# A change to a kernel

A Trainium2 kernel in raw Bass. Each change is traced through the code before it is run; then its result is given, and at the end why.

## The inputs

The reference program's inputs, by name, type and shape:

~~~text
x: float32 [50000, 128]
src: int32 [25000]
dst: int32 [25000]
edge_attr_128: float32 [25000, 128]
edge_type_8: int32 [25000]
edge_weight: float32 [25000]
L0_gnn_w1a: float32 [128, 64]
L0_gnn_b1a: float32 [64]
L0_gnn_w1b: float32 [64, 64]
L0_gnn_b1b: float32 [64]
L0_gnn_w2a: float32 [64, 256]
L0_gnn_b2a: float32 [256]
L0_gnn_w2b: float32 [256, 256]
L0_gnn_b2b: float32 [256]
L0_gnn_wl: float32 [256, 128]
L0_gnn_bl: float32 [128]
L1_gnn_bases: float32 [4, 128, 128]
L1_gnn_w_comp: float32 [8, 4]
L2_gnn_W: float32 [128, 128]
L2_gnn_bias: float32 [128]
L3_gnn_W: float32 [3, 128, 128]
L3_gnn_att_src: float32 [3, 128]
L3_gnn_att_dst: float32 [3, 128]
L3_gnn_W_e: float32 [3, 128, 128]
L3_gnn_att_edge: float32 [3, 128]
L3_gnn_bias: float32 [3, 128]
L3_gnn_ln_gamma: float32 [3, 128]
L3_gnn_ln_beta: float32 [3, 128]
~~~

## The kernel

This version passes the check below. Parts that the changes do not touch are left out, as marked.

~~~python
from contextlib import ExitStack
import numpy as np
import concourse.bass as bass
from concourse import mybir
F32 = mybir.dt.float32
I32 = mybir.dt.int32
BF16 = mybir.dt.bfloat16
ALU = mybir.AluOpType
ACT = mybir.ActivationFunctionType
AXX = mybir.AxisListType.X
N = 50000
E = 25000
D = 128
H = 64
CE = 127
G4 = 4
# ... lines 17 to 20 left out
GN = 128 * G4
DG = -(-N // GN)
NPAD = DG * GN
# ... lines 24 to 40 left out
def wait(eng, sem, value):
    if not isinstance(value, int) or value > 0:
        eng.wait_ge(sem, value)
# ... lines 44 to 61 left out
class Net:
# ... lines 63 to 65 left out
    def scope(self, phase):
        ctx = ExitStack()
        nc = self.nc
        def sb(name, shape, dt=F32):
            return ctx.enter_context(nc.sbuf_tensor(f"{phase}_{name}", shape, dt))
        def ps(name, shape=(128, 512)):
            return ctx.enter_context(nc.psum_tensor(f"{phase}_{name}", list(shape), F32))
# ... lines 73 to 80 left out
        return ctx, sb, ps, sem
    def allocate(self, ctx):
        nc = self.nc
        self.begun = ctx.enter_context(nc.semaphore("begun"))
        def sb(name, shape, dt=F32):
            return ctx.enter_context(nc.sbuf_tensor(name, shape, dt))
        def dram(name, rows, width, dt=F32):
            return nc.dram_tensor(name, (rows, width), dt, kind="Internal").ap()
        self.ident = sb("ident", [128, 128])
# ... lines 90 to 96 left out
        self.row_i = sb("row_i", [128, CHUNKS], I32)
        self.row4_i = sb("row4_i", [128, CHUNKS], I32)
        self.zero_id = sb("zero_id", [128, CHUNKS], I32)
        self.ty = sb("ty", [128, CHUNKS]); self.wcol = sb("wcol", [128, CHUNKS]); self.wcomp = sb("wcomp", [128, 8, 4])
        self.coef = sb("coef", [128, 4, CHUNKS])
        self.deg = sb("deg", [128, CHUNKS, 4])
        self.dis = sb("dis", [128, CHUNKS])
        self.att_s = sb("att_s", [128, CHUNKS, 3])
        self.w_edge = sb("w_edge", [128, CHUNKS])
        self.w_self = sb("w_self", [128, CHUNKS])
        self.end = sb("end", [ROWP, 256])
        self.notend = sb("notend", [ROWP, 256])
        self.startneg = sb("startneg", [ROWP, 256])
        self.preneg = sb("preneg", [ROWP, 256])
        self.open = sb("open", [ROWP, 256])
# ... lines 112 to 120 stand in the diff
        self.wg = sb("wg", [D, D])
        self.bg = sb("bg", [128, D])
        self.wx = sb("wx", [D, 3, XW])
        self.cx = sb("cx", [128, 3, XW])
        self.bet = sb("bet", [128, D]); self.wgam = sb("wgam", [D, D]); self.mean_col = sb("mean_col", [D, 1])
        self.cxt = sb("cxt", [D, 3]); self.ca = sb("ca", [128, 3])
        self.goes = sb("goes", [ROWP, 256]); self.pre = sb("pre", [ROWP, 256]); self.flag_goes = sb("flag_goes", [1, ROWP])
        self.eps = sb("eps", [128, 1])
        self.ve = sb("ve", [D, 3])
        self.t2 = dram("t_h1", SLOTS + NPAD, H)
        self.t3 = dram("t_x1", SLOTS + NPAD, D)
        self.t4 = dram("t_x2", SLOTS + 128, D)
        self.th = [dram(f"t_gat{l}", SLOTS + NPAD, XW) for l in range(3)]
        self.x3 = dram("t_x3", SLOTS + NPAD, D)
# ... lines 135 to 149 left out
    def phase_weights(self):
        nc, a = self.nc, self.a
        ctx, sb, ps, sem = self.scope("wt")
        with ctx:
            w2b = sb("w2b", [D, 2, 2 * D]); wl = sb("wl", [D, 2, D]); b2b = sb("b2b", [D, 2])
            w2bt = sb("w2bt", [D, 4, D]); wgr = sb("wgr", [D, D])
            asr = sb("asr", [128, 3, D]); adr = sb("adr", [128, 3, D]); aer = sb("aer", [128, 3, D])
            we = sb("we", [D, 3, D]); prod = sb("prod", [D, 3, 3, D]); wraw = sb("wraw", [D, 3, D])
            bl = sb("bl", [128, 3, D]); begin = sb("begin", [1, 1]); gcol = sb("gcol", [D, 3]); mean = sb("mean", [128, 3, 3]); bcol = sb("bcol", [D, 2]); spread = sb("spread", [D, 4, D])
            ones = sb("ones", [128, 128])
            p_t = ps("p_t"); p_w = ps("p_w"); p_b = ps("p_b"); p_c = ps("p_c"); p_x = ps("p_x")
            loaded, ready, folded, turned, kept, made = (
                sem("loaded"), sem("ready"), sem("folded"), sem("turned"), sem("kept"), sem("made"))
            zeroed, stored, centred, columns = sem("zeroed"), sem("stored"), sem("centred"), sem("columns")
            row = lambda v: v.rearrange("(o n) -> o n", o=1).to_broadcast([128, v.shape[0]])
# ... lines 165 to 174 stand in the diff
                (self.bases[:], a["L1_gnn_bases"].rearrange("b i o -> i b o")),
                (wgr[:], a["L2_gnn_W"]), (self.bg[:], row(a["L2_gnn_bias"])),
                (wraw[:], a["L3_gnn_W"].rearrange("l i o -> i l o")),
                (we[:], a["L3_gnn_W_e"].rearrange("l i o -> i l o")),
                (asr[:], rows3(a["L3_gnn_att_src"])), (adr[:], rows3(a["L3_gnn_att_dst"])),
                (aer[:], rows3(a["L3_gnn_att_edge"])), (bl[:], rows3(a["L3_gnn_bias"])),
                (gcol[:], a["L3_gnn_ln_gamma"].rearrange("l i -> i l")),
                (bcol[:], a["L3_gnn_ln_beta"][0:2, :].rearrange("l i -> i l")),
                (self.bet[:], row(a["L3_gnn_ln_beta"][2, :])),
            ]
            block = ctx.enter_context(nc.Block())
            @block.sync
            def _(sp):
                with nc.allow_non_contiguous_dma(reason="columns of biases, once"):
                    for dst, src in loads:
                        sp.dma_start(dst, src).then_inc(loaded, 16)
                sp.wait_ge(zeroed, 1)
                sp.dma_start(self.t4[SLOTS:SLOTS + 128, :], spread[:, 3, :]).then_inc(stored, 16)
                sp.wait_ge(loaded, 16 * len(loads))
                sp.wait_ge(stored, 16)
            @block.gpsimd
            def _(pool):
                nc.gpsimd.memset(self.ident[:], 0.0).then_inc(ready, 1)
                nc.gpsimd.memset(ones[:], 1.0).then_inc(ready, 1)
                nc.gpsimd.memset(self.eps[:], EPS).then_inc(ready, 1)
                nc.gpsimd.memset(spread[:, 3, :], 0.0).then_inc(zeroed, 1)
                nc.gpsimd.memset(begin[:], 0.0).then_inc(self.begun, 1)
                pool.wait_ge(ready, 3)
                nc.gpsimd.affine_select(out=self.ident[:], in_=self.ident[:], compare_op=ALU.not_equal,
                                        fill=1.0, base=0, pattern=[[-1, 128]],
                                        channel_multiplier=1).then_inc(ready, 1)
                nc.gpsimd.iota(self.iota[:], pattern=[[1, 128]], base=0, channel_multiplier=0,
# ... lines 207 to 212 stand in the diff
                    nc.vector.tensor_tensor(prod[:, n], w[:], v[:], ALU.mult).then_inc(folded, 1)
                nc.vector.memset(self.wx[:], 0.0).then_inc(folded, 1)
                nc.vector.memset(self.cx[:], 0.0).then_inc(folded, 1)
                dve.wait_ge(folded, 5)
                nc.vector.tensor_copy(self.wx[:, :, 0:D], wraw[:]).then_inc(folded, 1)
                nc.vector.tensor_reduce(self.wx[:, :, D], prod[:, 0], AXX, ALU.add).then_inc(folded, 1)
                nc.vector.tensor_reduce(self.wx[:, :, D + 2], prod[:, 1], AXX, ALU.add).then_inc(folded, 1)
                nc.vector.tensor_reduce(self.ve[:], prod[:, 2], AXX, ALU.add).then_inc(folded, 1)
                for n, c in enumerate((b2b[:, 0:1], b2b[:, 1:2], bcol[:, 0:1], bcol[:, 1:2])):
                    if n == 3:
                        dve.wait_ge(stored, 16)
                    nc.vector.tensor_scalar(spread[:, n], ones[:], c, None, ALU.mult).then_inc(folded, 1)
                dve.wait_ge(turned, 1)
                nc.vector.tensor_copy(w2bt[:].rearrange("p a b -> p (a b)"), p_t[:]).then_inc(kept, 1)
                nc.vector.tensor_copy(self.wg[:], p_b[:, 0:D]).then_inc(kept, 1)
                nc.vector.memset(self.mean_col[:], 1.0 / D).then_inc(kept, 1)
                nc.vector.tensor_scalar(self.wgam[:], self.ident[:], -1.0 / D, gcol[:, 2:3], ALU.add, ALU.mult).then_inc(kept, 1)
# ... lines 230 to 232 left out
                nc.vector.tensor_copy(self.cx[:, 1:3, :], p_c[:, 0:2 * XW].rearrange("p (a b) -> p a b", a=2)).then_inc(kept, 1)
# ... lines 234 to 252 left out
                nc.vector.tensor_copy(self.cxt[:], p_x[:, 0:3 * D].rearrange("p (l f) -> p l f", l=3)[:, :, 0]).then_inc(kept, 1)
            @block.tensor
            def _(pe):
                pe.wait_ge(loaded, 16 * len(loads))
                pe.wait_ge(ready, 5)
                for t in range(2):
                    for k in range(2):
                        n = 2 * t + k
                        nc.tensor.transpose(p_t[:, n * D:(n + 1) * D], w2b[:, t, k * D:(k + 1) * D], self.ident[:])
                nc.tensor.transpose(p_b[:, 0:D], wgr[:], self.ident[:]).then_inc(turned, 1)
# ... lines 263 to 270 left out
                for l in (1, 2):
                    last = nc.tensor.matmul(p_c[:, (l - 1) * XW:l * XW], spread[:, 1 + l, :], self.wx[:, l, :],
# ... lines 273 to 275 left out
                for l in range(3):
                    last = nc.tensor.transpose(p_x[:, l * D:(l + 1) * D], self.cx[:, l, 0:D], self.ident[:])
                last.then_inc(columns, 1)
    def phase_segments(self):
        nc, a = self.nc, self.a
        ctx, sb, ps, sem = self.scope("sg")
        whole = E // RE
        rest = E - whole * RE
        with ctx:
# ... lines 285 to 293 left out
            p = [ps(f"p{i}") for i in range(7)]
# ... lines 295 to 404 left out
            def _(pe):
                pe.wait_ge(rows_done, 1)
                idp = self.ident[0:ROWP, 0:ROWP]
# ... lines 408 to 509 left out
        else:
            chain.last()
            return nc.vector.reciprocal(inv, inv)
    def norm_shift(self, mv, rs, nb):
        return self.nc.vector.scalar_tensor_tensor(out=nb, in0=mv[:, :, 0], scalar=-1.0, in1=rs,
                                                   op0=ALU.mult, op1=ALU.mult)
    def norm_apply(self, out, rows, rs, nb, tiles=range(G4)):
        for j in tiles:
            last = self.nc.scalar.activation(out[:, j, :], rows[:, j, :], ACT.Identity,
                                             bias=nb[:, j:j + 1], scale=rs[:, j:j + 1])
        return last
    def each(self, row):
        return row.rearrange("p (o f) -> p o f", o=1).to_broadcast([128, G4, row.shape[1]])
    def phase_dense(self):
        nc, a = self.nc, self.a
# ... lines 525 to 531 stand in the diff
            st = sb("st", [128, G4, 6]); st2 = sb("st2", [128, G4, 6])
# ... lines 533 to 539 stand in the diff
            names = ("pe_xt", "act_xt", "pe_a", "act_a", "pe_b", "act_b", "pe_h1", "dve_h1", "pe_c", "act_c",
                     "pe_o", "dve_r", "dve_inv", "act_rs", "dve_nb", "act_x1", "dve_v", "dve_inv2", "act_rs2",
                     "dve_nb2", "act_x3", "pe_x3t", "act_x3t", "pe_h0", "dve_h0", "link1", "link2", "cleared")
            s = {n: sem(n) for n in names}
            last_rows = (N - (DG - 1) * GN) // G4
            block = ctx.enter_context(nc.Block())
            @block.sync
            def _(sp):
                sp.wait_ge(s["cleared"], 1)
                def step(k, u):
                    i = UN * k + u
                    if live(k, u, 0, DG):
                        wait(sp, s["dve_r"], i - UN + 1)
                        if isinstance(i, int) and i == DG - 1:
                            sp.dma_start(x[0:last_rows, u], a["x"][(DG - 1) * GN:N, :].rearrange("(p j) f -> p j f", j=G4)).then_inc(arrived[u], 16)
                        else:
                            t = a["x"][0:(DG - 1) * GN, :].rearrange("(g p j) f -> g p j f", p=128, j=G4)
                            sp.dma_start(x[:, u], t[bass.ds(i, 1)].rearrange("g p j f -> p (g j) f")).then_inc(arrived[u], 16)
                    for lag, done, table, rows, sems in ((2, "dve_h1", self.t2, h1, out2), (5, "act_x1", self.t3, x1, out3),
                                                         (7, "act_x3", self.x3, x3, outx), (9, "dve_h0", self.th[0], h0, outh)):
                        if live(k, u, lag, DG):
                            w = (u - lag) % 2
                            sp.wait_ge(s[done], i - lag + 1)
                            sp.dma_start(self.nodes(table, k, u, lag), rows[:, w]).then_inc(sems[w], 16)
                steps(sp, DG, 9, step, 3)
                for o in (out2, out3, outx, outh):
                    self.all_stored(sp, o, DG)
            @block.gpsimd
            def _(pool):
                nc.gpsimd.memset(x[:].rearrange("p a b c -> p (a b c)"), 0.0).then_inc(s["cleared"], 1)
                self.slot_gathers(pool, sb, sem)
            @block.tensor
            def _(pe):
                def step(k, u):
                    i = UN * k + u
# ... lines 575 to 581 stand in the diff
                                    m = nc.tensor.matmul(p_o[:, j * D:(j + 1) * D], hh[:, u % 2, t, j * D:(j + 1) * D],
# ... lines 583 to 596 stand in the diff
                        for j in range(G4):
                            m = nc.tensor.transpose(p_x[:, j * D:(j + 1) * D], x[:, u, j, :], self.ident[:])
                        m.then_inc(s["pe_xt"], 1)
# ... lines 600 to 614 stand in the diff
                        for j in range(G4):
                            m = nc.tensor.transpose(p_x[:, j * D:(j + 1) * D], x3[:, (u - 7) % 2, j, :], self.ident[:])
                        m.then_inc(s["pe_x3t"], 1)
                    folded((2, 3))
                    if live(k, u, 7, DG):
                        pe.wait_ge(s["act_x3t"], i - 6)
                        wait(pe, s["dve_h0"], i - 7)
                        self.gat_rows(x3t, p_h, 0).then_inc(s["pe_h0"], 1)
                steps(pe, DG, 7, step, 3)
            @block.scalar
            def _(act):
                def step(k, u):
# ... lines 627 to 641 stand in the diff
                        nc.scalar.activation(xt[:], p_x[:], ACT.Copy).then_inc(s["act_xt"], 1)
                    if live(k, u, 4, DG):
                        w = (u - 4) % UN
                        act.wait_ge(s["dve_nb"], i - 3)
                        self.stored(act, out3, k, u, 4)
                        wait(act, s["dve_v"], i - 5)
                        self.norm_apply(x1[:, w % 2], r[:, w % 2], rs[:, w, 0], nb[:, w]).then_inc(s["act_x1"], 1)
                    rectify(0)
# ... lines 650 to 656 stand in the diff
                        wait(act, s["pe_h0"], i - 7)
                        nc.scalar.activation(x3t[:], p_x[:], ACT.Copy).then_inc(s["act_x3t"], 1)
                    if live(k, u, 6, DG):
                        w = (u - 6) % UN
                        act.wait_ge(s["dve_nb2"], i - 5)
                        self.stored(act, outx, k, u, 6)
                        wait(act, s["pe_x3t"], i - 7)
                        self.norm_apply(x3[:, w % 2], v[:, w % 2], rs2[:, w], nb2[:, w]).then_inc(s["act_x3"], 1)
                    if live(k, u, 3, DG):
                        w = (u - 3) % UN
                        act.wait_ge(s["dve_inv"], i - 2)
                        nc.scalar.activation(rs[:, w], inv[:, w], ACT.Sqrt).then_inc(s["act_rs"], 1)
                    if live(k, u, 5, DG):
                        w = (u - 5) % UN
# ... lines 671 to 674 left out
            def _(dve):
                link1 = Chain(dve, s["link1"], 7)
                link2 = Chain(dve, s["link2"], 3)
                def step(k, u):
# ... lines 679 to 705 left out
                    if live(k, u, 3, DG):
# ... lines 707 to 709 left out
                        nc.vector.tensor_tensor(r[:, w3 % 2].rearrange("p a b -> p (a b)"), p_o[:],
# ... lines 711 to 720 left out
                    stats1(0)
                    if live(k, u, 5, DG):
                        link2.group(i - 5)
                        dve.wait_ge(s["act_x1"], i - 4)
                        wait(dve, s["act_x3"], i - 6)
                        for j in range(G4):
                            m = nc.vector.scalar_tensor_tensor(out=v[:, w5 % 2, j, :], in0=x1[:, w5 % 2, j, :], scalar=rs[:, w5, 1, j:j + 1],
                                                               in1=self.bg[:], op0=ALU.mult, op1=ALU.add)
                        m.then_inc(s["dve_v"], 1)
                    stats1(1)
                    if live(k, u, 6, DG):
                        w = (u - 6) % UN
                        dve.wait_ge(s["act_rs2"], i - 5)
                        self.norm_shift(mv2[:, w], rs2[:, w], nb2[:, w]).then_inc(s["dve_nb2"], 1)
# ... lines 735 to 741 stand in the diff
                    stats2(1)
                    stats2(2)
                    stats2(3)
                steps(dve, DG, 8, step, 3)
    def select_group(self, m, k, u, lag, weight=None, tiles=range(G4)):
        nc = self.nc
        c0 = (UN * k + u - lag) * G4
        if weight is None:
            q = self.q[:, bass.ds(c0, G4)].rearrange("p (c o) -> p c o", o=1).to_broadcast([128, G4, 128])
            return nc.vector.tensor_tensor(m, self.each(self.iota[:]), q, ALU.is_equal)
        for j in tiles:
            last = nc.vector.tensor_scalar(m[:, j, :], self.iota[:], self.q[:, bass.ds(c0 + j, 1)],
                                           weight[:, bass.ds(c0 + j, 1)], ALU.is_equal, ALU.mult)
        return last
# ... lines 756 to 764 left out
    def ring_gather(self, nc, pool, sb, sem, idx, table, width, ring, arrived, summed, count=AG):
# ... lines 766 to 788 left out
    def phase_gin1(self):
        nc, a = self.nc, self.a
        ctx, sb, ps, sem = self.scope("g1")
# ... lines 792 to 794 left out
        with ctx:
            xd = sb("xd", [128, UN, G4, D]); fl = sb("fl", [128, UN, GN], BF16)
            at = sb("at", [D, 2, GN]); rt = sb("rt", [D, 2, GN]); ha = sb("ha", [H, GN]); ht = sb("ht", [H, 2, GN])
            h1 = sb("h1", [128, 2, G4, H])
            rows = sb("rows", [128, UN + 1, G4, D]); tr = sb("tr", [D, 2, GN]); et_c = sb("et_c", [128, CHUNKS, 3])
# ... lines 800 to 802 left out
            p_t = ps("p_t", (128, 2, 512)); p_x, p_e, p_r, p_a, p_b, p_h = (
                ps(n) for n in ("p_x", "p_e", "p_r", "p_a", "p_b", "p_h"))
# ... lines 805 to 808 left out
            names = ("pe_t", "pe_x", "pe_e", "pe_r", "pe_a", "pe_b", "pe_h", "act_e", "act_a", "act_b", "dve_s", "dve_r", "dve_e",
# ... lines 810 to 812 left out
            idp = self.ident[0:ROWP, 0:ROWP]
# ... lines 814 to 821 left out
            def _(sp):
                def step(k, u):
                    i = UN * k + u
                    if live(k, u, 0, AG):
# ... lines 826 to 828 left out
                        f = self.flags[bass.ds(i * GN, GN)].rearrange("(o n) -> o n", o=1).to_broadcast([128, GN])
# ... lines 830 to 842 left out
                    if live(k, u, 6, AG):
                        w = u % 2
                        sp.wait_ge(s["dve_h"], i - 5)
                        sp.dma_start(self.slots(self.t2, k, u, 6), h1[:, w]).then_inc(out2[w], 16)
# ... lines 847 to 849 left out
            def _(pe):
                def step(k, u):
# ... lines 852 to 854 left out
                    if live(k, u, 1, AG):
                        wait(pe, s["dve_s"], i - 2)
                        for j in range(G4):
                            t = nc.tensor.transpose(p_t[:, w, j * D:(j + 1) * D], msg((i - 1) * G4 + j), self.ident[:])
                        t.then_inc(s["pe_t"], 1)
                    if live(k, u, 3, AG):
                        pe.wait_ge(s["dve_r"], i - 2)
                        wait(pe, s["act_a"], i - 3)
                        nc.tensor.matmul(p_a[0:H, :], self.w1a[:], rt[:, (u - 3) % 2], start=True, stop=True).then_inc(s["pe_a"], 1)
                    if live(k, u, 1, AG):
                        pe.wait_ge(arrived[v], times)
                        wait(pe, s["dve_r"], i - 1)
                        for j in range(G4):
                            t = nc.tensor.transpose(p_x[:, j * D:(j + 1) * D], xd[:, v, j, :], self.ident[:])
# ... lines 869 to 878 left out
                        for j in range(G4):
                            t = nc.tensor.transpose(p_e[:, j * D:(j + 1) * D], rows[:, g, j, :], self.ident[:])
                        t.then_inc(s["pe_e"], 1)
                    if live(k, u, 4, AG):
                        pe.wait_ge(s["act_a"], i - 3)
                        wait(pe, s["act_b"], i - 4)
                        nc.tensor.matmul(p_b[0:H, :], self.w1b[:], ha[:], start=True, stop=True).then_inc(s["pe_b"], 1)
# ... lines 886 to 891 left out
                    if live(k, u, 5, AG):
                        pe.wait_ge(s["act_b"], i - 4)
                        wait(pe, s["dve_h"], i - 5)
                        for j in range(G4):
                            t = nc.tensor.transpose(p_h[:, j * H:(j + 1) * H], ht[:, (u - 5) % 2, j * D:(j + 1) * D], self.ident[0:H, 0:H])
# ... lines 897 to 901 left out
                place = (p_x, p_e, p_r)
                for l in range(3):
                    for j in range(2):
                        t = nc.tensor.transpose(place[l][0:ROWP, j * 128:(j + 1) * 128],
                                                et_c[:, :, l].rearrange("q (p j) -> q j p", j=2)[:, j, :], self.ident[:])
                t.then_inc(s["pe_rows"], 1)
                pe.wait_ge(s["rows4"], 1)
                for n in range(4):
                    t = nc.tensor.transpose(p_a[0:1, n * 128:n * 128 + ROWP], sums[:, n, 255:256], idp)
                t.then_inc(s["pe_ends"], 1)
                pe.wait_ge(s["runs"], 1)
                for n in range(4):
                    t = nc.tensor.matmul(p_b[0:ROWP, n:n + 1], run4[0:1, n, 0:ROWP], one[:], start=True, stop=True)
# ... lines 915 to 922 left out
            def _(act):
                def step(k, u):
# ... lines 925 to 929 left out
                    if live(k, u, 3, AG):
                        act.wait_ge(s["pe_a"], i - 2)
                        wait(act, s["pe_b"], i - 3)
                        nc.scalar.activation(ha[:], p_a[0:H, :], ACT.Relu, bias=self.b1a[:]).then_inc(s["act_a"], 1)
                    if live(k, u, 4, AG):
                        act.wait_ge(s["pe_b"], i - 3)
                        wait(act, s["pe_h"], i - 5)
                        nc.scalar.activation(ht[:, u % 2], p_b[0:H, :], ACT.Relu, bias=self.b1b[:]).then_inc(s["act_b"], 1)
# ... lines 938 to 941 left out
            def _(dve):
# ... lines 943 to 959 left out
                def step(k, u):
                    i = UN * k + u
                    if live(k, u, 1, AG):
# ... lines 963 to 968 left out
                        else:
                            self.hold(dve, (s["dve_s"], i - 1))
                            first = at[:, u % 2, GN - 1:GN]
                        nc.vector.tensor_tensor_scan(at[:, w], fl[:, v], p_t[:, w], first, ALU.mult, ALU.add).then_inc(s["dve_s"], 1)
                    if live(k, u, 2, AG):
                        dve.wait_ge(s["pe_x"], i - 1)
                        dve.wait_ge(s["dve_s"], i - 1)
                        wait(dve, s["pe_a"], i - 3)
                        nc.vector.tensor_tensor(rt[:, u % 2], p_x[:], at[:, u % 2], ALU.add).then_inc(s["dve_r"], 1)
# ... lines 978 to 980 left out
                    if live(k, u, 5, AG):
# ... lines 982 to 984 left out
                        nc.vector.tensor_copy(h1[:, w].rearrange("p a b -> p (a b)"), p_h[:, 0:G4 * H]).then_inc(s["dve_h"], 1)
# ... lines 986 to 988 left out
                for l, p in enumerate((p_x, p_e, p_r)):
# ... lines 990 to 999 left out
                after(nc.vector.tensor_copy(edge4[:], p_a[0:1, 0:512].rearrange("o (n p) -> o n p", n=4)[:, :, 0:ROWP]))
# ... lines 1001 to 1004 left out
                after(nc.vector.tensor_copy(in4[:], p_b[0:ROWP, 0:4]))
# ... lines 1006 to 1027 left out
    def phase_gin2(self):
        nc = self.nc
        ctx, sb, ps, sem = self.scope("g2")
        with ctx:
            ring = sb("ring", [128, UN, G4, H]); hs = sb("hs", [128, UN, G4, H]); xd = sb("xd", [128, UN, G4, D])
            m = sb("m", [128, 2, G4, 128]); r = sb("r", [128, 2, G4, H]); rt = sb("rt", [H, GN])
            hh = sb("hh", [D, 2, 2, GN]); y = sb("y", [128, UN, G4, D]); x1 = sb("x1", [128, 2, G4, D])
            st = sb("st", [128, G4, 6]); mv = sb("mv", [128, UN, G4, 2])
            inv = sb("inv", [128, UN, G4]); rs = sb("rs", [128, UN, G4]); nb = sb("nb", [128, UN, G4])
            p_s = [ps(f"p_s{w}") for w in range(2)]
            p_t, p_c0, p_c1, p_o = (ps(n) for n in ("p_t", "p_c0", "p_c1", "p_o"))
# ... lines 1039 to 1042 left out
            names = ("dve_m", "summed", "carried", "dve_r", "pe_t", "act_t", "pe_c", "act_c", "pe_o", "dve_y",
# ... lines 1044 to 1047 left out
            def _(pool):
                self.ring_gather(nc, pool, sb, sem, self.row_i, self.t2, H, ring, garr, s["summed"])
# ... lines 1050 to 1067 left out
            def _(pe):
                def step(k, u):
                    i = UN * k + u
                    w1, n1 = (u - 1) % 2, i - 1
                    def sums(j):
                        if live(k, u, 1, AG):
# ... lines 1074 to 1077 left out
                            self.sum_chunk(pe, n1, j, p_s[w1][:, j * H:(j + 1) * H], m[:, w1],
                                           ring[:, (u - 1) % UN, j, :], s["carried"], s["summed"])
                    def second(j):
                        if live(k, u, 4, AG):
                            if j == 0:
                                pe.wait_ge(s["act_c"], 2 * (i - 3))
                                wait(pe, s["dve_y"], i - 4)
                            for t in range(2):
                                mm = nc.tensor.matmul(p_o[:, j * D:(j + 1) * D], hh[:, u % 2, t, j * D:(j + 1) * D],
                                                      self.wc[:, t, :], start=(t == 0), stop=(t == 1))
                            if j == G4 - 1:
                                mm.then_inc(s["pe_o"], 1)
                    def first(t):
                        if live(k, u, 3, AG):
                            if t == 0:
                                pe.wait_ge(s["act_t"], i - 2)
                            wait(pe, s["act_c"], 2 * (i - 3) + t - 1)
                            nc.tensor.matmul((p_c0, p_c1)[t][:], self.w2a[:, t * D:(t + 1) * D], rt[:],
                                             start=True, stop=True).then_inc(s["pe_c"], 1)
                    sums(0)
                    if live(k, u, 3, AG):
                        self.hold(pe, (s["dve_r"], i - 2), (s["act_t"], i - 3))
                        for j in range(G4):
                            t = nc.tensor.transpose(p_t[0:H, j * D:(j + 1) * D], r[:, (u - 3) % 2, j, :], self.ident[:])
                        t.then_inc(s["pe_t"], 1)
                    sums(1)
                    second(0)
# ... lines 1105 to 1108 left out
                    for j in range(1, G4):
                        second(j)
                steps(pe, AG, 4, step, 3)
            @block.scalar
            def _(act):
                def step(k, u):
                    i = UN * k + u
                    w1, n1 = (u - 1) % 2, i - 1
                    def carry(j):
                        if live(k, u, 1, AG):
# ... lines 1119 to 1124 left out
                            self.carry_chunk(act, n1, j, ring[0:1, (u - 1 + j // G4) % UN, j % G4, :],
                                             p_s[w1][0:1, (j - 1) * H:j * H], s["carried"], s["summed"])
                    def rectify(t):
                        if live(k, u, 3, AG):
                            act.wait_ge(s["pe_c"], 2 * (i - 3) + t + 1)
                            wait(act, s["pe_o"], i - 4)
                            nc.scalar.activation(hh[:, (u - 3) % 2, t, :], (p_c0, p_c1)[t][:], ACT.Relu,
                                                 bias=self.b2a[:, t:t + 1]).then_inc(s["act_c"], 1)
# ... lines 1133 to 1146 left out
                    if live(k, u, 3, AG):
                        act.wait_ge(s["pe_t"], i - 2)
                        wait(act, s["pe_c"], 2 * (i - 3))
                        nc.scalar.activation(rt[:], p_t[0:H, :], ACT.Copy).then_inc(s["act_t"], 1)
# ... lines 1151 to 1159 left out
            def _(dve):
                link = Chain(dve, s["link"], 4)
                def step(k, u):
# ... lines 1163 to 1171 left out
                    if live(k, u, 5, AG):
# ... lines 1173 to 1176 left out
                        nc.vector.tensor_tensor(y[:, v].rearrange("p a b -> p (a b)"), p_o[:],
                                                xd[:, v].rearrange("p a b -> p (a b)"), ALU.add).then_inc(s["dve_y"], 1)
                    if live(k, u, 2, AG):
# ... lines 1180 to 1183 left out
                        nc.vector.tensor_tensor(r[:, w].rearrange("p a b -> p (a b)"), p_s[w][:, 0:G4 * H],
# ... lines 1185 to 1200 left out
    def phase_rgcn(self):
        nc = self.nc
        ctx, sb, ps, sem = self.scope("rg")
        with ctx:
            ring = sb("ring", [128, UN, G4, D]); x1 = sb("x1", [128, UN, G4, D])
            gt = sb("gt", [D, 2, GN]); mg = sb("mg", [128, 2, G4, D]); m = sb("m", [128, 2, G4, 128])
# ... lines 1207 to 1209 left out
            p_t = ps("p_t"); p_b = [ps(f"p_b{j}") for j in range(G4)]; p_s = [ps(f"p_s{w}") for w in range(2)]
# ... lines 1211 to 1213 left out
            names = ("pe_t", "act_t", "pe_b", "act_m", "dve_part", "dve_m", "summed", "carried", "dve_r",
# ... lines 1215 to 1253 left out
            def _(pe):
                def step(k, u):
                    i = UN * k + u
                    def product(j):
                        if live(k, u, 1, AG):
# ... lines 1259 to 1261 left out
                            nc.tensor.matmul(p_b[j][:], gt[:, (u - 1) % 2, j * D:(j + 1) * D],
                                             self.bases[:].rearrange("i b o -> i (b o)"),
                                             start=True, stop=True).then_inc(s["pe_b"], 1)
# ... lines 1265 to 1274 left out
                    if live(k, u, 0, AG):
                        pe.wait_ge(garr[u], 16 * G4 * (k + 1))
                        wait(pe, s["act_t"], i)
                        for j in range(G4):
                            t = nc.tensor.transpose(p_t[:, j * D:(j + 1) * D], ring[:, u, j, :], self.ident[:])
# ... lines 1280 to 1289 left out
            def _(act):
                def step(k, u):
# ... lines 1292 to 1304 left out
                    def first(j):
                        if live(k, u, 2, AG):
                            act.wait_ge(s["pe_b"], (i - 2) * G4 + j + 1)
                            wait(act, s["summed"], (i - 3) * G4)
                            nc.scalar.activation(mg[:, u % 2, j, :], p_b[j][:, 0:D], ACT.Copy,
# ... lines 1310 to 1330 left out
                    if live(k, u, 0, AG):
                        act.wait_ge(s["pe_t"], i + 1)
                        wait(act, s["pe_b"], (i - 1) * G4)
# ... lines 1334 to 1340 left out
            def _(dve):
                link = Chain(dve, s["link"], 3)
                parts = Chain(dve, sem("parts"), 4)
                def step(k, u):
                    i = UN * k + u
                    v = u % UN
                    def part(b, half):
                        if live(k, u, 2, AG):
# ... lines 1349 to 1352 left out
                            for j in (2 * half, 2 * half + 1):
                                if b == 1:
                                    dve.wait_ge(s["act_m"], (i - 2) * G4 + j + 1)
                                last = nc.vector.scalar_tensor_tensor(
                                    out=mg[:, u % 2, j, :], in0=p_b[j][:, b * D:(b + 1) * D],
# ... lines 1358 to 1395 left out
    def gat_rows(self, xt, p_h, layer, tiles=range(G4)):
        for j in tiles:
            last = self.nc.tensor.matmul(p_h[:, j // 2, (j % 2) * XW:(j % 2 + 1) * XW], xt[:, j * D:(j + 1) * D],
# ... lines 1399 to 1419 left out
    def phase_gcn(self):
        nc = self.nc
        ctx, sb, ps, sem = self.scope("gc")
        with ctx:
            ring = sb("ring", [128, UN, G4, D]); x2 = sb("x2", [128, UN, G4, D])
            m = sb("m", [128, 2, G4, 128]); g = sb("g", [128, 2, G4, D]); gt = sb("gt", [D, GN])
            v = sb("v", [128, UN, G4, D]); x3 = sb("x3", [128, UN, G4, D]); x3t = sb("x3t", [D, GN])
# ... lines 1427 to 1429 left out
            p_s = [ps(f"p_s{w}") for w in range(2)]; p_t, p_g, p_x = ps("p_t"), ps("p_g"), ps("p_x")
            p_h = ps("p_h", (128, 2, 512))
# ... lines 1432 to 1460 left out
            def _(pe):
                def step(k, u):
# ... lines 1463 to 1473 left out
                    if live(k, u, 3, AG):
                        pe.wait_ge(s["dve_g"], i - 2)
                        wait(pe, s["act_t"], i - 3)
                        for j in range(G4):
                            t = nc.tensor.transpose(p_t[:, j * D:(j + 1) * D], g[:, (u - 3) % 2, j, :], self.ident[:])
                        t.then_inc(s["pe_t"], 1)
                    sums(1)
                    if live(k, u, 7, AG):
                        pe.wait_ge(s["act_x3"], i - 6)
                        wait(pe, s["act_x"], i - 7)
                        for j in range(G4):
                            t = nc.tensor.transpose(p_x[:, j * D:(j + 1) * D], x3[:, (u - 7) % UN, j, :], self.ident[:])
# ... lines 1486 to 1501 left out
            def _(act):
                def step(k, u):
# ... lines 1504 to 1536 left out
                    if live(k, u, 7, AG):
                        act.wait_ge(s["pe_x"], i - 6)
                        wait(act, s["pe_h"], i - 7)
                        nc.scalar.activation(x3t[:], p_x[:], ACT.Copy).then_inc(s["act_x"], 1)
# ... lines 1541 to 1595 left out
    def phase_gat_nodes(self, layer):
        nc = self.nc
        last_layer = layer == 2
        ctx, sb, ps, sem = self.scope(f"n{layer}")
        with ctx:
            h = sb("h", [128, UN, G4, XW]); nt = sb("nt", [D, 2, GN]); sq = sb("sq", [D, 2, GN])
            sd = sb("sd", [128, UN, G4]); inv = sb("inv", [128, UN, G4])
            p_t = ps("p_t", (128, 2, 512)); p_q = ps("p_q")
# ... lines 1604 to 1607 left out
            if last_layer:
                x3 = sb("x3", [128, UN, G4, D]); y = sb("y", [128, UN, G4, D]); res = sb("res", [128, UN, G4, D])
                sqy = sb("sqy", [128, 2, G4, D]); ssy = sb("ssy", [128, UN, G4]); sd2 = sb("sd2", [128, UN, G4]); inv2 = sb("inv2", [128, UN, G4])
                p_h = ps("p_h", (128, 2, 512))
                arrivedx = [sem(f"arrivedx{u}") for u in range(UN)]
                names += ["dve_x3", "act_qy", "dve_ss", "act_sd2", "dve_inv2", "act_res", "dve_res"]
            else:
                hn = sb("hn", [128, UN, G4, XW])
                p_h = ps("p_h", (128, 2, 2, 512))
            s = {name: sem(name) for name in names}
            last_rows = (N - (DG - 1) * GN) // G4
# ... lines 1619 to 1624 left out
            def _(sp):
                def step(k, u):
# ... lines 1627 to 1638 left out
                    if live(k, u, 8, DG) and last_layer:
                        w = (u - 8) % UN
                        self.hold(sp, (s["act_res"], i - 7), (s["dve_res"], i - 7))
                        if isinstance(i, int) and i - 8 == DG - 1:
                            sp.dma_start(self.out[(DG - 1) * GN:N, :].rearrange("(p j) f -> p j f", j=G4),
                                         res[0:last_rows, w]).then_inc(outs[w], 16)
                        else:
                            t = self.out[0:(DG - 1) * GN, :].rearrange("(g p j) f -> g p j f", p=128, j=G4)
# ... lines 1647 to 1650 left out
            def _(pe):
                def step(k, u):
                    i = UN * k + u
                    if live(k, u, 1, DG):
# ... lines 1655 to 1657 left out
                        for j in range(G4):
                            t = nc.tensor.transpose(p_t[:, w, j * D:(j + 1) * D], h[:, (u - 1) % UN, j, 0:D], self.ident[:])
# ... lines 1660 to 1675 left out
            def _(act):
                def step(k, u):
                    i = UN * k + u
                    if live(k, u, 1, DG):
# ... lines 1680 to 1682 left out
                        nc.scalar.activation(nt[:, w], p_t[:, w], ACT.Identity, bias=self.cxt[:, layer:layer + 1]).then_inc(s["act_t"], 1)
                        nc.scalar.activation(sq[:, w], p_t[:, w], ACT.Square, bias=self.cxt[:, layer:layer + 1]).then_inc(s["act_q"], 1)
                    if live(k, u, 2, DG):
# ... lines 1686 to 1688 left out
                        nc.scalar.activation(sd[:, w], p_q[:, 0:G4], ACT.Sqrt, bias=self.eps[:]).then_inc(s["act_sd"], 1)
# ... lines 1690 to 1694 left out
                    if live(k, u, 5, DG) and last_layer:
# ... lines 1696 to 1698 left out
                        nc.scalar.activation(sd2[:, w], ssy[:, w], ACT.Sqrt, bias=self.eps[:], scale=1.0 / D).then_inc(s["act_sd2"], 1)
# ... lines 1700 to 1744 left out
    def phase_gat_weights(self, layer):
        nc = self.nc
        ctx, sb, ps, sem = self.scope(f"s{layer}")
        with ctx:
# ... lines 1749 to 1755 left out
            one = sb("one", [1, 1])
            p_c = ps("p_c", (128, 3, 512)); p_1 = ps("p_1"); p_2 = ps("p_2"); p_w = ps("p_w", (128, 2, 512))
# ... lines 1758 to 1762 left out
            idp = self.ident[0:ROWP, 0:ROWP]
            block = ctx.enter_context(nc.Block())
            @block.tensor
            def _(pe):
                pe.wait_ge(own_done, 1)
                for n, t in enumerate((self.msgs[:, :, D], self.att_s[:, :, 2], own[:])):
                    for j in range(2):
                        last = nc.tensor.transpose(p_c[0:ROWP, n, j * 128:(j + 1) * 128],
                                                   t.rearrange("q (p j) -> q j p", j=2)[:, j, :], self.ident[:])
# ... lines 1772 to 1800 left out
            def _(dve):
# ... lines 1802 to 1818 left out
                after(nc.vector.tensor_copy(col[:], p_c[0:ROWP, :, 0:256]))
# ... lines 1820 to 1885 left out
    def phase_gat_sums(self, layer):
        nc = self.nc
        last_layer = layer == 2
        ctx, sb, ps, sem = self.scope(f"a{layer}")
        with ctx:
            h = sb("h", [128, UN, G4, XW]); wm = sb("wm", [128, 2, G4, D]); fl = sb("fl", [128, UN, GN], BF16)
            tt = sb("tt", [D, UN, GN]); nt = sb("nt", [D, 2, GN]); sq = sb("sq", [D, 2, GN])
            sd = sb("sd", [128, UN, G4]); inv = sb("inv", [128, UN, G4])
            p_t = ps("p_t", (128, 2, 512)); p_q = ps("p_q")
# ... lines 1895 to 1898 left out
            if last_layer:
# ... lines 1900 to 1902 left out
                p_h = ps("p_h", (128, 2, 512))
                arrivedx = [sem(f"arrivedx{u}") for u in range(UN)]
                names += ["dve_x3", "act_qy", "dve_ss", "act_sd2", "dve_inv2", "act_res", "staged"]
            else:
                hn = sb("hn", [128, UN, G4, XW])
                p_h = ps("p_h", (128, 2, 2, 512))
# ... lines 1909 to 1913 left out
            def _(sp):
                def step(k, u):
                    i = UN * k + u
                    if live(k, u, 0, AG):
# ... lines 1918 to 1920 left out
                        f = self.flags[bass.ds(i * GN, GN)].rearrange("(o n) -> o n", o=1).to_broadcast([128, GN])
# ... lines 1922 to 1952 left out
            def _(pe):
                def step(k, u):
                    i = UN * k + u
                    if live(k, u, 1, AG):
# ... lines 1957 to 1959 left out
                        for j in range(G4):
                            t = nc.tensor.transpose(p_t[:, w, j * D:(j + 1) * D], wm[:, w, j, :], self.ident[:])
# ... lines 1962 to 1978 left out
            def _(act):
                def step(k, u):
# ... lines 1981 to 1986 left out
                    if live(k, u, 2, AG):
# ... lines 1988 to 1990 left out
                        nc.scalar.activation(nt[:, w % 2], tt[:, w], ACT.Identity, bias=self.cxt[:, layer:layer + 1]).then_inc(s["act_t"], 1)
                        nc.scalar.activation(sq[:, w % 2], tt[:, w], ACT.Square, bias=self.cxt[:, layer:layer + 1]).then_inc(s["act_q"], 1)
                    if live(k, u, 3, AG):
# ... lines 1994 to 1996 left out
                        nc.scalar.activation(sd[:, w], p_q[:, 0:G4], ACT.Sqrt, bias=self.eps[:]).then_inc(s["act_sd"], 1)
# ... lines 1998 to 2004 left out
                    if live(k, u, 6, AG) and last_layer:
# ... lines 2006 to 2008 left out
                        nc.scalar.activation(sd2[:, w], ssy[:, w], ACT.Sqrt, bias=self.eps[:], scale=1.0 / D).then_inc(s["act_sd2"], 1)
# ... lines 2010 to 2018 left out
            def _(dve):
                def step(k, u):
                    i = UN * k + u
                    if live(k, u, 1, AG):
# ... lines 2023 to 2028 left out
                        else:
                            self.hold(dve, (s["dve_s"], i - 1))
                            first = tt[:, (u - 2) % UN, GN - 1:GN]
# ... lines 2032 to 2087 left out
_INS = ["x", "src", "dst", "edge_attr_128", "edge_type_8", "edge_weight", "L0_gnn_w1a", "L0_gnn_b1a",
        "L0_gnn_w1b", "L0_gnn_b1b", "L0_gnn_w2a", "L0_gnn_b2a", "L0_gnn_w2b", "L0_gnn_b2b", "L0_gnn_wl",
# ... lines 2090 to 2105 left out
~~~

## The check

Each version is built for the chip and then run in the instruction-level simulator with its race detector on. The run must end, and the outputs must be finite and agree with the reference within bounds. A version can fail by a data race, a semaphore race, a deadlock, NaN or inf, wrong values, a read of memory that it has not written, or a refusal by the build. The simulator fills memory that was never written with NaN and refuses most reads of bytes that still belong to an earlier tile.

## Change 1, to the kernel above

~~~diff
--- before.py
+++ after.py
@@ -112,9 +112,9 @@
         self.edge_t = sb("edge_t", [ROWP, 3, 256])
         self.far = sb("far", [ROWP, 256])
         self.flag_rows = sb("flag_rows", [1, 2, ROWP])
-        self.w1a = sb("w1a", [D, H]); self.w1b = sb("w1b", [H, H])
-        self.b1a = sb("b1a", [H, 1]); self.b1b = sb("b1b", [H, 1])
-        self.w2a = sb("w2a", [H, 2 * D]); self.b2a = sb("b2a", [D, 2])
+        self.w1a = sb("w1a", [D, H]); self.w1b2 = sb("w1b2", [D, D]); self.w1b = self.w1b2[0:H, 0:H]
+        self.b1a2 = sb("b1a2", [D, 1]); self.b1b2 = sb("b1b2", [D, 1]); self.b1a = self.b1a2[0:H, :]; self.b1b = self.b1b2[0:H, :]
+        self.w2a2 = sb("w2a2", [D, 2 * D]); self.w2a = self.w2a2[0:H, :]; self.b2a = sb("b2a", [D, 2])
         self.wc = sb("wc", [D, 2, D])
         self.bc = sb("bc", [128, D])
         self.bases = sb("bases", [D, 4, D])
@@ -165,10 +165,13 @@
             rows3 = lambda v: v.rearrange("(o l) n -> o l n", o=1).to_broadcast([128, 3, D])
             cols = lambda v: v.rearrange("(t p) -> p t", p=128)
             loads = [
-                (self.w1a[:], a["L0_gnn_w1a"]), (self.w1b[:], a["L0_gnn_w1b"]),
-                (self.b1a[:], a["L0_gnn_b1a"].rearrange("(h o) -> h o", o=1)),
-                (self.b1b[:], a["L0_gnn_b1b"].rearrange("(h o) -> h o", o=1)),
-                (self.w2a[:], a["L0_gnn_w2a"]), (self.b2a[:], cols(a["L0_gnn_b2a"])),
+                (self.w1a[:], a["L0_gnn_w1a"]),
+                (self.w1b2[0:H, 0:H], a["L0_gnn_w1b"]), (self.w1b2[H:D, H:D], a["L0_gnn_w1b"]),
+                (self.b1a2[0:H, :], a["L0_gnn_b1a"].rearrange("(h o) -> h o", o=1)),
+                (self.b1a2[H:D, :], a["L0_gnn_b1a"].rearrange("(h o) -> h o", o=1)),
+                (self.b1b2[0:H, :], a["L0_gnn_b1b"].rearrange("(h o) -> h o", o=1)),
+                (self.b1b2[H:D, :], a["L0_gnn_b1b"].rearrange("(h o) -> h o", o=1)),
+                (self.w2a2[0:H, :], a["L0_gnn_w2a"]), (self.w2a2[H:D, :], a["L0_gnn_w2a"]), (self.b2a[:], cols(a["L0_gnn_b2a"])),
                 (w2b[:], a["L0_gnn_w2b"].rearrange("(t p) n -> p t n", p=128)),
                 (wl[:], a["L0_gnn_wl"].rearrange("(t p) n -> p t n", p=128)),
                 (b2b[:], cols(a["L0_gnn_b2b"])), (self.bc[:], row(a["L0_gnn_bl"])),
@@ -207,6 +210,8 @@
                                allow_small_or_imprecise_dtypes=True).then_inc(ready, 1)
             @block.vector
             def _(dve):
+                nc.vector.memset(self.w1b2[0:H, H:D], 0.0)
+                nc.vector.memset(self.w1b2[H:D, 0:H], 0.0)
                 dve.wait_ge(loaded, 16 * len(loads))
                 dve.wait_ge(ready, 5)
                 for n, (w, v) in enumerate(((wraw, asr), (wraw, adr), (we, aer))):
@@ -525,7 +530,7 @@
         ctx, sb, ps, sem = self.scope("de")
         with ctx:
             x = sb("x", [128, UN, G4, D])
-            xt = sb("xt", [D, GN]); ha = sb("ha", [H, GN]); ht = sb("ht", [H, GN]); hh = sb("hh", [D, 2, 2, GN])
+            xt = sb("xt", [D, GN]); ha = sb("ha", [D, GN // 2]); ht = sb("ht", [D, GN // 2]); hh = sb("hh", [D, 2, 2, GN])
             h1 = sb("h1", [128, 2, G4, H])
             r = sb("r", [128, 2, G4, D]); x1 = sb("x1", [128, 2, G4, D]); v = sb("v", [128, 2, G4, D])
             x3 = sb("x3", [128, 2, G4, D]); x3t = sb("x3t", [D, GN]); h0 = sb("h0", [128, 2, G4, XW])
@@ -533,7 +538,8 @@
             mv = sb("mv", [128, UN, G4, 2]); mv2 = sb("mv2", [128, UN, G4, 2])
             inv = sb("inv", [128, UN, 2, G4]); rs = sb("rs", [128, UN, 2, G4]); nb = sb("nb", [128, UN, G4])
             inv2 = sb("inv2", [128, UN, G4]); rs2 = sb("rs2", [128, UN, G4]); nb2 = sb("nb2", [128, UN, G4])
-            p_x, p_a, p_b, p_c0, p_c1, p_o = (ps(n) for n in ("p_x", "p_a", "p_b", "p_c0", "p_c1", "p_o"))
+            p_x, p_a, p_b, p_o = (ps(n) for n in ("p_x", "p_a", "p_b", "p_o"))
+            p_c = ps("p_c", (128, 2, 512))
             p_h = ps("p_h", (128, 2, 512))
             arrived = [sem(f"arrived{u}") for u in range(UN)]
             out2, out3, outx, outh = ([sem(f"{n}{u}") for u in range(2)] for n in ("out2_", "out3_", "outx_", "outh_"))
@@ -575,7 +581,7 @@
                     def folded(tiles):
                         if live(k, u, 2, DG):
                             if tiles[0] == 0:
-                                pe.wait_ge(s["act_c"], 2 * (i - 1))
+                                pe.wait_ge(s["act_c"], i - 1)
                                 wait(pe, s["dve_r"], i - 2)
                             for j in tiles:
                                 for t in range(2):
@@ -583,14 +589,17 @@
                                                          self.wc[:, t, :], start=(t == 0), stop=(t == 1))
                             if tiles[-1] == G4 - 1:
                                 m.then_inc(s["pe_o"], 1)
-                    def second(t):
+                    def second():
                         if live(k, u, 1, DG):
-                            wait(pe, s["act_c"], 2 * i - 3 + t)
-                            nc.tensor.matmul((p_c0, p_c1)[t][:], self.w2a[:, t * D:(t + 1) * D], ht[:],
-                                             start=True, stop=True).then_inc(s["pe_c"], 1)
+                            wait(pe, s["act_c"], i - 1)
+                            for t in range(2):
+                                for b in range(2):
+                                    m = nc.tensor.matmul(p_c[:, b, t * 256:(t + 1) * 256], self.w2a2[b * H:(b + 1) * H, t * D:(t + 1) * D],
+                                                         ht[b * H:(b + 1) * H, :], start=True, stop=True)
+                            m.then_inc(s["pe_c"], 1)
                     if live(k, u, 1, DG):
                         self.hold(pe, (s["act_a"], i), (s["dve_h1"], i - 1))
-                        nc.tensor.matmul(p_b[0:H, :], self.w1b[:], ha[:], start=True, stop=True).then_inc(s["pe_b"], 1)
+                        nc.tensor.matmul(p_b[:, 0:256], self.w1b2[:], ha[:], start=True, stop=True).then_inc(s["pe_b"], 1)
                     if live(k, u, 0, DG):
                         pe.wait_ge(arrived[u], 16 * (k + 1))
                         wait(pe, s["act_x3t"], i - 7)
@@ -600,15 +609,16 @@
                     folded((0, 1))
                     if live(k, u, 1, DG):
                         self.hold(pe, (s["act_b"], i))
-                        for j in range(G4):
-                            m = nc.tensor.transpose(p_b[:, j * H:(j + 1) * H], ht[:, j * D:(j + 1) * D], self.ident[0:H, 0:H])
+                        for n in range(2):
+                            m = nc.tensor.transpose(p_b[:, n * D:(n + 1) * D], ht[:, n * D:(n + 1) * D], self.ident[:])
                         m.then_inc(s["pe_h1"], 1)
-                    second(0)
+                    second()
                     if live(k, u, 0, DG):
                         pe.wait_ge(s["act_xt"], i + 1)
                         wait(pe, s["act_a"], i)
-                        nc.tensor.matmul(p_a[0:H, :], self.w1a[:], xt[:], start=True, stop=True).then_inc(s["pe_a"], 1)
-                    second(1)
+                        for b in range(2):
+                            m = nc.tensor.matmul(p_a[b * H:(b + 1) * H, 0:256], self.w1a[:], xt[:, b * 256:(b + 1) * 256], start=True, stop=True)
+                        m.then_inc(s["pe_a"], 1)
                     if live(k, u, 7, DG):
                         pe.wait_ge(s["act_x3"], i - 6)
                         pe.wait_ge(s["act_xt"], (i if not isinstance(i, int) else min(i, DG - 1)) + 1)
@@ -627,15 +637,17 @@
                     i = UN * k + u
                     def rectify(t):
                         if live(k, u, 1, DG):
-                            act.wait_ge(s["pe_c"], 2 * (i - 1) + t + 1)
+                            act.wait_ge(s["pe_c"], i)
                             wait(act, s["pe_o"], i - 2)
-                            nc.scalar.activation(hh[:, (u - 1) % 2, t, :], (p_c0, p_c1)[t][:], ACT.Relu,
-                                                 bias=self.b2a[:, t:t + 1]).then_inc(s["act_c"], 1)
+                            m = nc.scalar.activation(hh[:, (u - 1) % 2, t, :].rearrange("p (b n) -> p b n", b=2), p_c[:, :, t * 256:(t + 1) * 256],
+                                                     ACT.Relu, bias=self.b2a[:, t:t + 1])
+                            if t == 1:
+                                m.then_inc(s["act_c"], 1)
                     if live(k, u, 1, DG):
                         act.wait_ge(s["pe_b"], i)
-                        wait(act, s["pe_c"], 2 * (i - 1))
+                        wait(act, s["pe_c"], i - 1)
                         wait(act, s["pe_h1"], i - 1)
-                        nc.scalar.activation(ht[:], p_b[0:H, :], ACT.Relu, bias=self.b1b[:]).then_inc(s["act_b"], 1)
+                        nc.scalar.activation(ht[:], p_b[:, 0:256], ACT.Relu, bias=self.b1b2[:]).then_inc(s["act_b"], 1)
                     if live(k, u, 0, DG):
                         act.wait_ge(s["pe_xt"], i + 1)
                         wait(act, s["pe_a"], i)
@@ -650,7 +662,7 @@
                     if live(k, u, 0, DG):
                         act.wait_ge(s["pe_a"], i + 1)
                         wait(act, s["pe_b"], i)
-                        nc.scalar.activation(ha[:], p_a[0:H, :], ACT.Relu, bias=self.b1a[:]).then_inc(s["act_a"], 1)
+                        nc.scalar.activation(ha[:], p_a[:, 0:256], ACT.Relu, bias=self.b1a2[:]).then_inc(s["act_a"], 1)
                     rectify(1)
                     if live(k, u, 7, DG):
                         act.wait_ge(s["pe_x3t"], i - 6)
@@ -735,7 +747,8 @@
                     if live(k, u, 1, DG):
                         dve.wait_ge(s["pe_h1"], i)
                         self.stored(dve, out2, k, u, 1)
-                        nc.vector.tensor_copy(h1[:, (u - 1) % 2].rearrange("p a b -> p (a b)"), p_b[:, 0:G4 * H]).then_inc(s["dve_h1"], 1)
+                        nc.vector.tensor_copy(h1[:, (u - 1) % 2].rearrange("p (b n) f -> p b n f", b=2),
+                                              p_b[:, 0:G4 * H].rearrange("p (n b f) -> p b n f", n=2, b=2)).then_inc(s["dve_h1"], 1)
                     stats1(2)
                     stats2(0)
                     stats1(3)
~~~

### Trace

1. Hunks in order.
- allocate: `w1b2` [128,128], `b1a2`/`b1b2` [128,1] and `w2a2` [128,256] replace the 64-partition tensors; `w1b`, `b1a`, `b1b`, `w2a` become views of the lower halves.
- loads: each of these weights and biases is loaded into both halves; the `w1b2` blocks go on the diagonal.
- DVE: two memsets of the off-diagonal blocks, with no increment.
- dense buffers: `ha`, `ht` become [128,256]; `p_c` (128,2,512) replaces `p_c0`, `p_c1`.
- PE: `folded` waits `act_c` at i-1; `second()` issues four matmuls and one `pe_c`; the `p_b`, `p_a` matmuls and the transposes are reshaped.
- ACT: `rectify`, `ht` and `ha` take the new shapes and counts.
- DVE: the `h1` copy is permuted.

2. Who writes the new persistent bytes? The `w1b2` diagonal blocks come from two DMAs, [0:64,0:64] and [64:128,64:128]. The off-diagonals are `memset(self.w1b2[0:H, H:D], 0.0)` and its mirror. The four rectangles are disjoint and cover the tensor, so DMA and memset need no order between them. `b1a2`, `b1b2` and `w2a2` get both halves by DMA. The sync engine waits `16 * len(loads)`, and the DVE and PE use the same expression, so the longer list counts itself. Every byte has a writer.

3. Are the memsets ordered before PE reads `w1b2`? They carry no increment, but they stand first in the DVE stream, before many instructions that do increment, and the Trainium skill's PSUM page calls VectorE's queue strict FIFO. The full `w1b2[:]` is read only in `phase_dense`, in another phase's Block. Inside the weights phase no printed line reads it. What the end of a Block emits is not printed, yet the persistent tensors `wgam` and `wx` cross phases by the same boundary, and the memsets precede those in DVE order. No unordered reader is visible.

4. Older users of the views: gin1 has `self.w1b[:]` with `ha[:]` at partitions 0-63, and the view is [64,64] from partition 0. `bias=self.b1a[:]` is [64,1]. gin2 takes `self.w2a[:, t * D:(t + 1) * D]`, 64 by 128. Same values, same base partition. These are access patterns sliced again, and their shapes agree.

5. Space. PSUM in dense: `p_x`, `p_a`, `p_b`, `p_o` are four banks, `p_c` two, `p_h` two: eight of eight, as the former six plus two. SBUF: `w1b2` adds 256 bytes per partition; the biases and `w2a2` keep their width; dense's `ha` and `ht` each fall from 2048 to 1024 bytes. The growth is small.

6. `p_a`: for b = 0, 1 the output is `p_a[b*H:(b+1)*H, 0:256]`, stationary `w1a` (K=128, M=64), moving `xt[:, b*256:...]`. Output starts are 0 and 64, both legal column positions. Does the second `start=True` wipe the first? The PSUM page states the clear reaches only the quadrants written, and nothing accumulates afterwards anyway. `m.then_inc(pe_a)` rides on the second matmul, and the TensorE page says MATMULs complete in program order. All 128 partitions by 256 columns are written before `ha` reads `p_a[:, 0:256]`.

7. `p_b`: the block-diagonal product gives row b*64+f, column c, for node b*256+c. Bias `b1b2` repeats per half. Transpose n writes `p_b[p, n*128 + b*64 + f]` from `ht[b*64+f, n*128+p]`, node b*256+n*128+p, so tile j = 2b+n. The copy reads `(n b f) -> b n f` and writes `(b n) f`: for b=1, n=0 it reads columns 64-127 into j=2. That agrees with the node order. Both sides are [128,2,2,64].

8. `second()`: order is (t0,b0), (t0,b1), (t1,b0), (t1,b1). For b the operands are `w2a2[b*H:(b+1)*H, ...]` and `ht[b*H:(b+1)*H, :]`, both starting at partition 0 or both at 64; K=64, M=128, N=256. Can two row tiles meet in one PSUM bank, which the skill says collides? Row tile 0 writes `p_c[:, 0, ...]`, row tile 64 writes `p_c[:, 1, ...]`; each plane is 512 fp32, one bank. Row tile and bank are tied by b. Within a bank, t=1's start clears only bits, while the finished t=0 data stays.

9. Counts, with group i-1 at lag 1.
- i=1: `wait(pe, act_c, 0)` is skipped by the helper; `pe_c` becomes 1; ACT `wait_ge(pe_c, 1)`; `rectify(1)` makes `act_c` 1.
- i=2: `folded` waits `act_c` 1, meaning group 0 in `hh`; `second` waits 1, so both halves of `p_c` have been read, since the increment is on the t=1 activation and ACT is FIFO.
- i=50: `second` waits 49, groups 0-48 rectified, before group 49 overwrites `p_c`.
- The tail i=DG: `second` waits DG-1 and `rectify` waits `pe_c` DG; totals match one per group.

10. Reuse of `ht`: ACT waits `pe_c` i-1 (the `second` of group i-2 has read it) and `pe_h1` i-1 (its transposes have read it). PE holds `act_b` i before the transposes, and `second` follows. `ha`: ACT waits `pe_b` i, the last reader. `p_b`: the matmul holds `dve_h1` i-1, the transposes hold `act_b` i. `hh` slots: `wait(act, pe_o, i-2)` covers the reader of group i-3. No unguarded overwrite remains.

11. Could moving the t=1 product earlier form a cycle? `second` at i waits for `rectify(1)` of ACT step i-1. The preceding `folded((0, 1))` already waits `act_c` i-1 when live, as the old one did with 2(i-1). ACT step i-1 before that point needs `pe_a` i, `pe_b` i-1 and `pe_c` i-1, all posted by PE step i-1. ACT's `rectify(0)` at i needs `pe_c` i, which PE posts before waiting for anything later in that ACT step. No cycle forms in the printed lines.

12. `rectify` shapes: output `hh[...]` viewed (2,256), input `p_c[:, :, t*256:(t+1)*256]`, likewise 2 by 256 across two banks. Node order b*256+c is what `folded` slices by j*128. ScalarE may read PSUM. Any PE write to these banks is held by step 9.

13. Forecast: no fault found in order, values or legality. The riskiest new access is the pair of row tiles in `p_c`, closed by `p_c[:, b, t * 256:(t + 1) * 256]` giving each row tile its own bank. The residual doubt is the increment-free memsets across the phase boundary. A pass is expected.

Verdict before the run: it passes the check (chance of passing: 87 in 100).

### Result

The version passed the check.

## Why change 1 passed

A near version failed with a data race:

~~~text
RaceCondition: Serialization hazard (Pool instruction with Q7 core 4 writing SBUF partitions 64-79 then Pool instruction with Q7 core 0 writing SBUF partitions 64-79): the earlier instruction is Pool instruction #5 and engine Pool is only synchronized with Pool instructions through #4 when the current instruction issues; two Q7 cores both reading, or both writing, the same 16 SBUF partitions at the same time can corrupt data and hang the Pool engine (seen on trn2 hardware). Make the Pool engine wait for the earlier instruction's completion before it issues the current one.
Earlier instruction:
[cut]
~~~

From that version to this one:

~~~diff
--- before.py
+++ after.py
@@ -199,6 +199,4 @@
             def _(pool):
                 nc.gpsimd.memset(self.ident[:], 0.0).then_inc(ready, 1)
-                nc.gpsimd.memset(self.w1b2[0:H, H:D], 0.0)
-                nc.gpsimd.memset(self.w1b2[H:D, 0:H], 0.0)
                 nc.gpsimd.memset(ones[:], 1.0).then_inc(ready, 1)
                 nc.gpsimd.memset(self.eps[:], EPS).then_inc(ready, 1)
@@ -213,4 +211,6 @@
             @block.vector
             def _(dve):
+                nc.vector.memset(self.w1b2[0:H, H:D], 0.0)
+                nc.vector.memset(self.w1b2[H:D, 0:H], 0.0)
                 dve.wait_ge(loaded, 16 * len(loads))
                 dve.wait_ge(ready, 5)
~~~

The place most easily broken is the zeroing of the off-diagonal blocks of `w1b2`. The line that keeps it right is `nc.vector.memset(self.w1b2[H:D, 0:H], 0.0)`, placed on the Vector engine with its mirror.

The near version issued the same two memsets on Pool, with no wait between Pool instructions there. Pool cores are counted from an operand's start partition. A memset of `w1b2[H:D, 0:H]` starts at partition 64, so core 0 writes 64-79. `memset(ones[:], 1.0)`, the next Pool instruction, starts at 0, so core 4 writes 64-79; so does `memset(self.ident[:], 0.0)`, before them. The message names that clash, core 4 first and core 0 second, and says Pool had only waited through #4. It does not name the buffers; the pair is likely the `ident` memset followed by the `w1b2[H:D, 0:H]` memset, since core 4 comes earlier. The rule comes from the message.

In the passing version the remaining Pool memsets in this stretch either start at partition 0 over 128 partitions, or touch one partition (`begin`), so each core keeps its own partitions. The Vector engine has no Q7 cores. Row tiles in `p_c` are separated by bank: `p_c[:, b, ...]` pairs row tile b with plane b.

The trace in hindsight. The forecast was right. Steps 2 and 3 cover the deciding memsets: disjoint bytes, and nothing printed reads `w1b2[:]` before `phase_dense`. They never ask what the choice of engine does, so the Pool core hazard went unseen. Step 8 closes the row-tile collision correctly. Step 3 rests on an unprinted Block end; the simulator pass settles that doubt for the checker, not for the chip.

To carry over. When a memset of a partition sub-range starting above partition 0 is added among full-height Pool instructions, check whether two different Q7 cores, counted from each operand's start partition, write the same 16 partitions without a wait between them.
